# A change to a kernel

A Trainium2 kernel in raw Bass. Each change is traced through the code before it is run; then its result is given, and at the end why.

## The inputs

From the reference program:

~~~python
kernel_name = 'mk_metaformer_d1_conv_nhwc256_r4_9af472'
~~~

The reference program's inputs, by name, type and shape:

~~~text
x: float32 [2, 32, 32, 64]
L0_conv_W_prep: float32 [64, 1280]
L0_conv_b_prep: float32 [1280]
L0_conv_intrinsic: float32 [8, 15, 15, 65]
L0_conv_W_fin: float32 [256, 64]
L0_conv_b_fin: float32 [64]
L0_ffn_Wr: float32 [64, 8]
L0_ffn_br: float32 [8]
L0_ffn_ln_g: float32 [8, 64]
L0_ffn_ln_b: float32 [8, 64]
L0_ffn_W1: float32 [8, 64, 256]
L0_ffn_b1: float32 [8, 256]
L0_ffn_W2: float32 [8, 256, 64]
L0_ffn_b2: float32 [8, 64]
~~~

## The kernel

This version passes the check below. Parts that the changes do not touch are left out, as marked.

~~~python
import math
from contextlib import ExitStack
import concourse.bass as bass
from concourse import mybir
F32 = mybir.dt.float32
F32R = mybir.dt.float32r
I32 = mybir.dt.int32
BF16 = mybir.dt.bfloat16
ALU = mybir.AluOpType
ACT = mybir.ActivationFunctionType
AX = mybir.AxisListType
P = 128
C = 64
NH, HD = 8, 32
WH = 8
WT = WH * WH
NW = 32
NPAIR = NW // 2
NG = NPAIR // 4
TOK = NW * WT
SIDE = 2 * WH - 1
NREL = SIDE * SIDE
NE, HID = 8, 256
EPS_C, EPS_T, EPS_S = 1e-6, 1e-5, 1e-5
QN, Q, K_, KM, V = range(5)
LAG = 16
SLOT = 8
# ... lines 28 to 41 left out
    plan += [(("v", 0), 6, 1), (("v", 1), 7, 1), (("score", 0), 0, 1), (("score", 1), 1, 1)]
    plan += [(("s", tile), 2 + tile % 4, 1) for tile in range(16)]
    for step in range(LAG + NG * 4 + 2):
        plan += [(u, b, r) for u, b, r in pe_steps(step)]
    return plan
def at_step(j, lag):
    return 4 * j + lag + (1 if j >= 2 and (7 if j == 2 else 8) <= lag < 16 else 0) \
        - (1 if j == 3 and lag == 5 else 0)
def pe_steps(t):
    s = []
    if t < NPAIR:
        if t % 2 == 0:
            s += [(("score", t), 0, 1), (("score", t + 1), 1, 1)] if t else []
            if t + 2 < NPAIR:
                s += [(("v", t + 2), 6, 1), (("v", t + 3), 7, 1)]
    if 1 <= t <= NPAIR:
        s.append((("o", t - 1), 2 + (t - 1) % 2, 1))
    def late(lag, *uses):
        return [((use[0], j) + use[1:], bank, 1) for j in range(NG) if t == at_step(j, lag) for use, bank in uses]
    u = t - LAG
    if u < 0:
        return s + late(5, (("ss",), 4)) + late(9, (("on", 0), 5), (("on", 1), 3)) + late(6, (("st",), 5)) \
            + late(10, (("y",), 4)) + late(13, (("x2",), 6)) + late(14, (("lg",), 7))
    if u < 4 * NG:
        s += [(("h", 4 * u + k), k, 1) for k in range(4)]
    s += late(9, (("on", 0), 6))
    if 1 <= u <= 4 * NG:
        s.append((("e", u - 1), 4 + (u - 1) % 2, 1))
    return s + late(9, (("on", 1), 7)) + late(13, (("x2",), 6)) + late(14, (("lg",), 6 if t == at_step(1, 14) else 7)) \
        + late(10, (("y",), 6)) + late(5, (("ss",), 6)) + late(6, (("st",), 7)) + late(16, (("gt",), 7)) \
        + late(LAG + 5, (("out",), 7))
def metaformer_kernel(nc, x, W_prep, b_prep, rel, rel0, W_fin, b_fin, Wr, br, ln_g, ln_b, W1, b1,
                      W2, b2, out):
    before, at_fill, at_drain = {}, {}, {}
    fills, drains = [0] * 8, [0] * 8
    open_part = {}
# ... lines 78 to 83 left out
        before[use] = (bank, open_part.pop(bank, drains[bank]))
# ... lines 85 to 87 left out
    with ExitStack() as ctx:
        sem = lambda name: ctx.enter_context(nc.semaphore(name))
        bank_filled = [sem(f"bank{b}_filled") for b in range(8)]
        bank_drained = [sem(f"bank{b}_drained") for b in range(8)]
        PS = [ctx.enter_context(nc.psum_tensor(f"PS{b}", [P, 512], F32)) for b in range(8)]
        def filled(*use):
            return bank_filled[at_fill[use][0]], at_fill[use][1]
        def drained(*use):
            return bank_drained[at_drain[use][0]], at_drain[use][1]
        base = 16640
        arena = ctx.enter_context(nc.sbuf_tensor("arena", [P, (229344 - base - 512) // 4], F32))
        cursor = [base]
        def sb(name, shape, dt=F32, at=None):
            size = 2 if dt == BF16 else 4
            for n in shape[1:]:
                size *= n
            size = -(-size // 32) * 32
            where = at if at is not None else cursor
            t = nc.alloc_sbuf_tensor_at(name, shape, dt, offset=where[0])
            where[0] += size
            return t
        XR = sb("XR", [P, NPAIR, C])
        W2s = sb("W2s", [P, 16, C])
        XF = sb("XF", [P, NW, WT])
        XC = sb("XC", [P, TOK])
        WV = sb("WV", [P, 256])
        WF = sb("WF", [P, 2, C])
        W1E = sb("W1E", [P, 4 * HID])
        IDN = sb("IDN", [P, P])
        CEN = sb("CEN", [P, P])
        BFB = sb("BFB", [P, C])
        ONES2 = sb("ONES2", [P, 32])
        TRI = sb("TRI", [P, NE, NE], BF16)
        BP = sb("BP", [P, 10])
# ... lines 122 to 124 left out
        LNG = sb("LNG", [P, NE])
        LNB = sb("LNB", [P, NE])
        BRB = sb("BRB", [P, NE])
        WRs = sb("WRs", [P, NE])
        WRR = sb("WRR", [P, 2, NE], F32R)
        MV = sb("MV", [P, NPAIR, 2])
        RZ = sb("RZ", [P, 3, NG, 4])
        NHALF = sb("NHALF", [P, 32])
        BNS = sb("BNS", [P, 4, 6])
        S2 = sb("S2", [P, 2])
        SEL = sb("SEL", [P, 2, P])
# ... lines 136 to 138 left out
        SCN = sb("SCN", [P, NPAIR, 2, 4, WT])
        sq_at = [cursor[0]]
        SQ = sb("SQ", [P, NPAIR, 512])
        y_at = [cursor[0]]
        Y = sb("Y", [P, SLOT, 8, P])
        late = [cursor[0]]
        TMG = sb("TMG", [P, 16, 512])
        WS = sb("WS", [C, 1024], at=sq_at)
        WT_ = sb("WT_", [P, 4, 2, 2, C], at=sq_at)
        REL = sb("REL", [P, 2, 2, NREL], at=sq_at)
        RB = sb("RB", [P, NREL], at=sq_at)
        TAM = sb("TAM", [P, SLOT, SIDE, SIDE], at=sq_at)
        BPS = sb("BPS", [P, SLOT], at=sq_at)
        VE = sb("VE", [P, NPAIR], at=sq_at)
        RS = sb("RS", [P, NPAIR], at=sq_at)
        RA = sb("RA", [P, NPAIR], at=sq_at)
        BNX = sb("BNX", [P, NPAIR, 6], at=sq_at)
        WARM = sb("WARM", [P, 1], at=sq_at)
        RN = nc.alloc_sbuf_tensor_at("RN", [P, 4], F32, offset=rn_at)
        NB = sb("NB", [P, NPAIR], at=sq_at)
        AT = sb("AT", [P, SLOT, C], at=sq_at)
        XM = sb("XM", [P, NW], at=sq_at)
        HOP = [sb(f"HOP{n}", [P, 512], at=sq_at) for n in range(2)]
        assert sq_at[0] <= y_at[0]
        GB = nc.alloc_sbuf_tensor_at("GB", [P, 2, 4, 512], F32, offset=scn_at[0])
        OR = sb("OR", [P, 8, 4, 2, HD + 1], at=late)
        ON = sb("ON", [P, 4, 2, 4, HD], at=late)
        ONT = sb("ONT", [P, 4, 2, P], at=late)
        VA = sb("VA", [P, 4, 4, 2], at=late)
        VB = sb("VB", [P, 4, 4, 2], at=late)
        RSC = sb("RSC", [P, 4, 4, 2], at=late)
        PX = sb("PX", [P, 4, NE], at=late)
        M1 = sb("M1", [P, 4], at=late)
        AR = sb("AR", [P, 4, NE], at=late)
        PG = [sb(f"PG{n}", [P, NE, 4], at=late) for n in range(2)]
        SR = [sb(f"SR{n}", [P, 512], at=late) for n in range(3)]
        SSB = sb("SSB", [P, 512], at=late)
        LG = sb("LG", [P, 4, NE], at=late)
        PR = sb("PR", [P, 4, NE], at=late)
        Z2 = sb("Z2", [P, 4, 2, C], at=late)
        CG = sb("CG", [P, 4, NE, NE], at=late)
        CE = sb("CE", [P, 4, NE, NE], BF16, at=late)
        cursor[0] = max(cursor[0], late[0])
        BV = [sb(f"BV{n}", [P, 2, 4, 2, HD + 1]) for n in range(4)]
        early, w_at = [cursor[0]], [cursor[0]]
        XN = sb("XN", [P, NPAIR, 2, C], at=early)
        TAN = sb("TAN", [P, SLOT, SIDE, SIDE], at=early)
        TNT = TMG
# ... lines 187 to 191 left out
        HR = [sb(f"HR{n}", [P, 512], at=y_at) for n in range(8)]
        GT = [sb(f"GT{n}", [4 * NE, P], at=y_at) for n in range(2)]
        AC = [sb(f"AC{n}", [P, 512], at=y_at) for n in range(2)]
        GM = sb("GM", [P, 512], at=y_at)
        gates = nc.dram_tensor("gates", [NG, 4, 2, 512], F32).ap()
        moved = nc.dram_tensor("moved", [2, WT * NW, 256], F32).ap()
# ... lines 198 to 201 left out
        lnb_in = sem("lnb_in")
        b1_in = sem("b1_in")
        reln_in = sem("reln_in")
        relm_in = sem("relm_in")
        rel0_in = sem("rel0_in")
        small_in = sem("small_in")
        moved_out = [sem(f"moved_out{half}") for half in range(2)]
        hop_added = sem("hop_added")
        moved_in = sem("moved_in")
        w1r_in = sem("w1r_in")
        result_out = sem("result_out")
        dve_step = sem("dve_step")
        pool_step = sem("pool_step")
# ... lines 215 to 228 left out
        on_ready = sem("on_ready")
        rsc_ready = sem("rsc_ready")
# ... lines 231 to 242 left out
        sqp_ready = sem("sqp_ready")
        w1h_ready = sem("w1h_ready")
        w1l_ready = sem("w1l_ready")
        gate_done = sem("gate_done")
        xb_ready = sem("xb_ready")
        N_SMALL = 9
        N_MOVED = 16 * 16
        def twice(x):
            return x.unsqueeze(1).to_broadcast([P, 2, C])
        block = ctx.enter_context(nc.Block())
        @block.sync
        def _(sp):
            for j in range(2):
                sp.dma_start(XR[:, 4 * j:4 * j + 4, :], x[:, 4 * j:4 * j + 4, :]).then_inc(x_in[j], 16)
            sp.dma_start(WS[:, :], W_prep[:, 0:V * 256]).then_inc(wprep_in, 16)
            sp.dma_start(REL[:, 1, :, :], rel[:, 1, :, :]).then_inc(relm_in, 16)
            sp.dma_start(REL[:, 0, :, :], rel[:, 0, :, :]).then_inc(reln_in, 16)
            for r in range(2):
                sp.dma_start(WV[C * r:C * r + C, :], W_prep[:, V * 256:]).then_inc(wv_in, 16)
            for r in range(2):
                sp.dma_start(W1E[C * r:C * r + C, :].rearrange("p (e h) -> p e h", e=4),
                             W1[:, 4 * r:4 * r + 4, :]).then_inc(w1e_in, 16)
            sp.dma_start(B1[:, :], b1).then_inc(b1_in, 16)
            for dst, src in ((B2[:, :], b2), (LNG[0:C, :], ln_g), (LNG[C:P, :], ln_g),
                             (BFB[:, :], b_fin.partition_broadcast(P)),
                             (BRB[:, :], br.partition_broadcast(P)), (WRs[0:C, :], Wr), (WRs[C:P, :], Wr),
                             (WF[:, :, :], W_fin), (W2s[:, :, :], W2)):
                sp.dma_start(dst, src).then_inc(small_in, 16)
            for d in range(2):
                sp.dma_start(W1R[d * C:d * C + C, :, :], W1).then_inc(w1r_in, 16)
            for tile in range(16):
                sp.wait_ge(*drained("m", tile))
                sp.dma_start(moved.rearrange("g n f -> n g f")[P * tile:P * tile + P, :, :],
                             TMG[:, tile, :].rearrange("p (g f) -> p g f", g=2)).then_inc(moved_out[tile // 8], 16)
            rows = moved.rearrange("g (i w) f -> (g i) w f", w=NW)
            for half in range(2):
                sp.wait_ge(moved_out[half], 16 * 8)
                for k in range(4):
                    for g in range(2):
                        lo = C * g + HD * half
                        sp.dma_start(SCN[lo:lo + HD, 4 * k:4 * k + 4, :, :, :].rearrange("p t b h o -> p (t b h o)"),
                                     rows[lo:lo + HD, 8 * k:8 * k + 8, :].rearrange("p w f -> p (w f)")).then_inc(moved_in, 16)
            def send_gates(j):
                sp.wait_ge(*drained("gt", j))
                if j >= 2:
                    sp.wait_ge(*drained("e", 4 * j - 5))
                sp.dma_start(gates[j].rearrange("a d (q n) -> (a d q) n", q=4), GT[j % 2][:, :]).then_inc(gt_out, 16)
                sp.wait_ge(gt_out, 16 * (j + 1))
                for ep in range(4):
                    if j:
                        sp.wait_ge(gates_in[ep], 32 * j)
                    for d in range(2):
                        sp.dma_start(GB[C * d:C * d + C, j % 2, ep, :],
                                     gates[j, ep, d].partition_broadcast(C)).then_inc(gates_in[ep], 16)
            def send_result(j):
                sp.wait_ge(*drained("out", j))
                sp.dma_start(out[:, 4 * j:4 * j + 4, :], XR[:, 4 * j:4 * j + 4, :]).then_inc(result_out, 16)
            send_gates(0)
            for j in range(1, NG):
                send_gates(j)
                send_result(j - 1)
            send_result(NG - 1)
            sp.wait_ge(result_out, 16 * NG)
        HOPS = (1, 4, 7, 10)
        @block.gpsimd
        def _(pool):
            n = [0]
            def step(ins):
                n[0] += 1
                ins.then_inc(pool_step, 1)
                pool.wait_ge(pool_step, n[0])
# ... lines 314 to 316 left out
            G = nc.gpsimd
# ... lines 318 to 320 left out
            step(pool.memset(CEN[C:P, C:P], -1.0 / WT))
            pool.tensor_tensor(CEN[:, :], CEN[:, :], IDN[:, :], ALU.add).then_inc(consts_ready, 1)
            pool.wait_ge(bp_in, 16)
            G.tensor_scalar(BPS[:, :], BP[:, 0:SLOT], 1.0 / C, None, ALU.mult).then_inc(bps_ready, 1)
            step(pool.memset(NHALF[:, :], -0.5))
            step(G.tensor_tensor(S2[:, :], IDN[:, 0:2], IDN[:, HD:HD + 2], ALU.add))
            for h in range(2, 4):
                step(G.tensor_tensor(S2[:, :], S2[:, :], IDN[:, HD * h:HD * h + 2], ALU.add))
            G.tensor_scalar(SEL[:, :, :], S2[:, :].unsqueeze(2).to_broadcast([P, 2, P]), 1.0 / C, None,
                            ALU.mult).then_inc(sel_ready, 1)
            for part, cols in enumerate((slice(0, 8), slice(8, NPAIR))):
                pool.wait_ge(mvx_ready, part + 1)
# ... lines 333 to 406 left out
            def begin(*use):
                bank, count = before[use]
                if count:
                    pe.wait_ge(bank_drained[bank], count)
                return PS[bank]
            def end(ins, *use):
                ins.then_inc(bank_filled[at_fill[use][0]], 1)
            def shift_bias():
                for r in range(2):
                    begin("b1", r)
                for e in range(4):
                    for c in range(2):
                        for r in range(2):
                            rows = slice(C * r, C * r + C)
                            m = nc.tensor.matmul(PS[4 + r][:, 2 * e + c:2 * e + c + 1],
                                                 W1E[rows, e * HID + c * P:e * HID + c * P + P],
                                                 LNB[rows, 4 * r + e:4 * r + e + 1], start=True, stop=True)
                            if (e, c) == (3, 1):
                                end(m, "b1", r)
            def weights():
                begin("wt")
                weight_bias(6, SLOT)
                warm(7)
                pe.wait_ge(wprep_in, 16)
                weight_products(6, SLOT).then_inc(km_ready, 1)
            def weight_bias(lo, hi):
                nc.tensor.matmul(PS[6][:, C * lo:C * hi], IDN[:, :], BPS[:, lo:hi].unsqueeze(2).to_broadcast([P, hi - lo, C]),
                                 start=True, stop=False)
            def weight_products(lo, hi):
                ps = PS[6]
                for n_ in range(lo, hi):
                    m = nc.tensor.matmul(ps[:, n_ * C:n_ * C + C], WS[:, n_ * P:n_ * P + P], CEN[0:C, 0:C],
                                         start=False, stop=(n_ in (5, 7)))
                return m
            def warm(times):
                for _ in range(times):
                    nc.tensor.matmul(PS[7][:, 0:P], IDN[:, :], IDN[:, :], start=True, stop=True)
# ... lines 444 to 461 left out
            def products():
                for g in range(2):
                    for h in range(4):
                        rows = slice(HD * h, HD * h + HD)
                        ps = begin("a", h) if g == 0 else PS[4 + h]
                        m = nc.tensor.matmul(ps[:, g * C:g * C + C], WT_[rows, Q, g, :, :].rearrange("p d c -> p (d c)"),
                                             WT_[rows, K_, g, 0, :], start=True, stop=True)
                        if g == 1:
                            end(m, "a", h)
# ... lines 471 to 497 left out
            def turned(tile):
                pe.wait_ge(*drained("n", tile))
                ps = begin("s", tile)
                for h in range(4):
                    m = nc.tensor.transpose(ps[:, h * P:h * P + P], TNT[:, tile, h * P:h * P + P], IDN[:, :])
                end(m, "s", tile)
            def values(t):
                for a in range(2):
                    begin("v", t + a)
                for b in range(2):
                    for g in range(2):
                        for a in range(2):
                            rows = slice(C * a, C * a + C)
                            lo = (2 * (t + a) + b) * WT
                            m = nc.tensor.matmul(PS[6 + a][C * g:C * g + C, b * P:b * P + P], XC[rows, lo:lo + WT],
                                                 WV[rows, g * P:g * P + P], start=True, stop=True)
                            if b + g == 2:
                                end(m, "v", t + a)
# ... lines 516 to 584 left out
            def weighted(t):
                pe.wait_ge(*drained("score", t))
                pe.wait_ge(*drained("v", t))
                ps = begin("o", t)
                for h in range(4):
                    for b in range(2):
                        dst = ps[b * C:b * C + C, h * 66:h * 66 + 66]
                        m = nc.tensor.matmul(dst, SR[t % 3][:, (2 * h + b) * C:(2 * h + b) * C + C],
                                             BV[t % 4][:, b, h, :, :].rearrange("p g d -> p (g d)"),
                                             start=True, stop=True)
                end(m, "o", t)
            def squares(j):
                pe.wait_ge(sq_ready, 2 * j + 2)
                pe.wait_ge(sqp_ready, 2 * j + 2)
                ps = begin("ss", j)
                for q in range(4):
                    m = nc.tensor.matmul(ps[32 * q:32 * q + 32, :], ONES2[:, :], SQ[:, 4 * j + q, :],
                                         start=True, stop=True)
                end(m, "ss", j)
            def hidden(n):
                u, r = divmod(n, 4)
                j, ep = divmod(u, 4)
                c, d = divmod(r, 2)
                col = (2 * ep + d) * HID + c * P
                ps = begin("h", n)
                nc.tensor.matmul(ps[:, :], W1H[:, col:col + P], X2[:, j * 512:j * 512 + 512], start=True, stop=False)
                end(nc.tensor.matmul(ps[:, :], W1L[:, col:col + P], X2[:, j * 512:j * 512 + 512],
                                     start=False, stop=True), "h", n)
            def down(u):
                ep = u % 4
                ps = begin("e", u)
                for c in range(2):
                    pe.wait_ge(*drained("h", 4 * u + 2 * c))
                    pe.wait_ge(*drained("h", 4 * u + 2 * c + 1))
                    for d in range(2):
                        m = nc.tensor.matmul(ps[d * C:d * C + C, :], W2s[:, 2 * (2 * ep + d) + c, :],
                                             HR[(4 * u + 2 * c + d) % 8][:, :], start=(c == 0), stop=(c == 1),
                                             skip_group_check=True)
                end(m, "e", u)
# ... lines 624 to 716 left out
        def copy_table(engine, copy, kind, h):
            engine.wait_ge(*filled(kind, h))
            bank = before[(kind, h)][0]
            src = PS[bank][:, 0:2 * NREL].rearrange("p (g r) -> p g r", g=2)
            if kind == "tn":
                src = src[:, :, ::-1]
            if kind == "tn":
                dst = TAN[:, 2 * h:2 * h + 2, :, :].rearrange("p g y x -> p g (y x)")
            else:
                dst = TAM[:, :, :, :].rearrange("p (g h) y x -> p g h (y x)", g=2)[:, :, h, :]
            copy(dst, src).then_inc(bank_drained[bank], 1)
        def copy_moved(engine, copy, tile):
            b = before[("m", tile)][0]
            engine.wait_ge(*filled("m", tile))
            copy(TMG[:, tile, :], PS[b][:, :]).then_inc(bank_drained[b], 1)
        def store_turn(engine, copy, tile):
            b = before[("n", tile)][0]
            engine.wait_ge(*filled("n", tile))
            copy(TNT[:, tile, :], PS[b][:, :]).then_inc(bank_drained[b], 1)
        def store_keys(engine, copy, n):
            part, slot = divmod(n, SLOT)
            bank = before[("yk", n)][0]
            engine.wait_ge(*filled("yk", n))
            copy(Y[:, slot, 4 * part:4 * part + 4, :].rearrange("p k o -> p (k o)"), PS[bank][:, :])\
                .then_inc(bank_drained[bank], 1)
        @block.scalar
        def _(act):
            A = nc.scalar.activation
# ... lines 745 to 754 left out
            def act_copy(dst, src):
                return A(dst, src, ACT.Copy)
            act.wait_ge(km_ready, 1)
            def weight_copies(lo, hi):
                for d in range(2):
                    last = A(WT_[:, lo:hi, :, d, :], PS[6][:, P * lo:P * hi].rearrange("p (k g c) -> p k g c", g=2, c=C),
                             ACT.Copy)
                return last
            weight_copies(KM, KM + 1).then_inc(wt_ready, 1)
            def normalised(part, qs):
                act.wait_ge(rx_ready, part)
                for q in qs:
                    last = A(XN[:, q, :, :], twice(XR[:, q, :]), ACT.Identity, scale=RS[:, q:q + 1], bias=NB[:, q:q + 1])
                last.then_inc(xn2_ready, 1)
# ... lines 769 to 772 left out
            for j in (1, 0):
                b = before[("xt", j)][0]
                act.wait_ge(*filled("xt", j))
                A(XF[:, 8 * j:8 * j + 8, :].rearrange("p w o -> p (w o)"), PS[b][:, :], ACT.Copy,
                  bias=1.0).then_inc(bank_drained[b], 1)
            act.wait_ge(*filled("wt"))
            weight_copies(QN, KM).then_inc(bank_drained[6], 1)
            for tile in range(0, 16, 2):
                copy_moved(act, act_copy, tile)
# ... lines 782 to 784 left out
                if tile == 8:
                    for h in range(4):
                        act.wait_ge(*filled("a", h))
                        A(AT[:, :, :].rearrange("p (g h) c -> p g h c", g=2)[:, :, h, :],
                          PS[4 + h][:, 0:P].rearrange("p (g c) -> p g c", g=2),
                          ACT.Copy).then_inc(bank_drained[4 + h], 1)
            act.wait_ge(small_in, 16 * N_SMALL)
            A(WRR[:, 0, :], WRs[:, :], ACT.Copy).then_inc(wrh_ready, 1)
            def high_weights(e):
                A(W1H[:, e * HID:e * HID + HID], W1R[:, e, :], ACT.Copy,
                  scale=LNG[:, e:e + 1]).then_inc(w1h_ready, 1)
            act.wait_ge(w1r_in, 32)
            for j in (2, 3):
                act.wait_ge(*filled("xt", j))
            for m in range(8):
                store_keys(act, act_copy, 2 * m)
                if m % 2:
                    high_weights(m // 2)
            for half in range(2):
                act.wait_ge(moved_out[half], 16 * 8)
            for m in range(8):
                store_turn(act, act_copy, 2 * m)
                if m % 2:
                    high_weights(4 + m // 2)
            def value_copies(tv):
                if tv < 4:
                    act.wait_ge(bv_zeroed, tv + 1)
                else:
                    act.wait_ge(*filled("o", tv - 4))
                b = 6 + tv % 2
                act.wait_ge(*filled("v", tv))
                for g in range(2):
                    last = A(BV[tv % 4][g * C:g * C + C, :, :, g, 0:HD].rearrange("p b h d -> p (b h) d"),
                             PS[b][g * C:g * C + C, 0:256].rearrange("p (n d) -> p n d", d=HD), ACT.Copy)
                last.then_inc(bank_drained[b], 1)
            value_copies(0)
            value_copies(1)
            for k in range(4):
# ... lines 823 to 825 left out
                act.wait_ge(*filled("s", HOPS[k]))
                A(HOP[k % 2][:, :], PS[b][:, :], ACT.Copy).then_inc(bank_drained[b], 1)
            def hidden_act(n):
                u, r = divmod(n, 4)
                ep = u % 4
                c, d = divmod(r, 2)
                col = 2 * (2 * ep + d) + c
                act.wait_ge(*filled("h", n))
                if n >= 8:
                    act.wait_ge(*filled("e", u - 2))
                b = n % 4
                A(HR[n % 8][:, :], PS[b][:, :], ACT.Gelu, bias=B1P[:, col:col + 1]).then_inc(bank_drained[b], 1)
            def high_half(t):
                for j in range(NG):
                    if t == at_step(j, 13):
                        act.wait_ge(*filled("x2", j))
                        b = before[("x2", j)][0]
                        A(X2[:, 512 * j:512 * j + 512], PS[b][:, :], ACT.Copy).then_inc(x2hi_ready, 1)
            def output_transposed(t):
                for j in range(NG):
                    if t != at_step(j, 9):
                        continue
                    for half in range(2):
                        act.wait_ge(*filled("on", j, half))
                        b = before[("on", j, half)][0]
                        if half == 0 and j >= 1:
                            act.wait_ge(*filled("y", j - 1))
                        A(ONT[:, 2 * half:2 * half + 2, :, :].rearrange("p q g o -> p (q g o)"), PS[b][:, :],
                          ACT.Copy).then_inc(bank_drained[b], 1)
            def sums_copied(j):
                if j >= 1:
                    act.wait_ge(*filled("st", j - 1))
                act.wait_ge(*filled("ss", j))
                b = before[("ss", j)][0]
                A(SSB[:, :], PS[b][:, :], ACT.Copy).then_inc(bank_drained[b], 1)
            def tokens_normalised(j):
                act.wait_ge(rz_ready, 2 * j + 1)
                for q in range(4):
                    last = A(Z2[:, q, :, :], twice(XR[:, 4 * j + q, :]), ACT.Identity, scale=RZ[:, 0, j, q:q + 1],
                             bias=RN[:, q:q + 1])
                last.then_inc(z2_ready, 1)
            def router_tanh(j):
                act.wait_ge(arg_ready, j + 1)
                A(PX[:, :, :], AR[:, :, :], ACT.Tanh).then_inc(tanh_ready, 1)
            for t in range(LAG + 4 * NG + 1):
# ... lines 871 to 873 left out
                if 1 <= t <= NPAIR:
                    a = t - 1
                    if a >= 8:
                        act.wait_ge(on_ready, a - 7)
                    act.wait_ge(*filled("o", a))
                    A(OR[:, a % 8, :, :, :].rearrange("p h w d -> p (h w d)"), PS[2 + a % 2][:, 0:264],
                      ACT.Copy).then_inc(bank_drained[2 + a % 2], 1)
                if t in (5, 9, 13):
                    sums_copied((t - 5) // 4)
                if t < LAG:
                    output_transposed(t)
                    high_half(t)
                if t < NPAIR and t % 2 == 0:
                    act.wait_ge(*drained("score", t))
                    A(SQ[:, t, :], SR[t % 3][:, :], ACT.Square).then_inc(sq_ready, 1)
                u = t - LAG
                if 0 <= u < 4 * NG:
                    if u == 0:
                        act.wait_ge(*filled("score", NPAIR - 1))
                        act.wait_ge(*drained("b1", 0))
                        act.wait_ge(*drained("b1", 1))
# ... lines 895 to 906 left out
        def _(dve):
            n = [0]
            def step(ins):
                n[0] += 1
                ins.then_inc(dve_step, 1)
                dve.wait_ge(dve_step, n[0])
            V_ = nc.vector
            def moments(xin, j):
                for q in range(4):
                    last = V_.bn_stats(BNS[:, q, :], xin[:, q, :])
                step(last)
                for q in range(4):
                    last = V_.bn_aggr(MV[:, 4 * j + q, :], BNS[:, q, :])
                return last
# ... lines 921 to 929 left out
            def normalised(part, qs):
                dve.wait_ge(rs_ready, part)
                for q in qs:
                    last = V_.scalar_tensor_tensor(out=XN[:, q, :, :], in0=twice(XR[:, q, :]), scalar=MV[:, q, 0:1],
                                                   in1=RS[:, q:q + 1].unsqueeze(2).to_broadcast([P, 2, C]),
                                                   op0=ALU.subtract, op1=ALU.mult)
                last.then_inc(xn_ready, 1)
# ... lines 937 to 941 left out
            for j in (3, 2):
                b = before[("xt", j)][0]
                dve.wait_ge(*filled("xt", j))
                V_.tensor_scalar(XF[:, 8 * j:8 * j + 8, :].rearrange("p w o -> p (w o)"), PS[b][:, :], 1.0, None,
                                 ALU.add).then_inc(bank_drained[b], 1)
            def window_sums(j):
                dve.wait_ge(*drained("xt", j))
                V_.tensor_reduce(XM[:, 8 * j:8 * j + 8], XF[:, 8 * j:8 * j + 8, :], AX.X, ALU.add).then_inc(xm_ready, 1)
            for tile in range(1, 16, 2):
                copy_moved(dve, V_.tensor_copy, tile)
# ... lines 952 to 955 left out
            def low_weights(e):
                dve.wait_ge(w1h_ready, e + 1)
                cols = slice(e * HID, e * HID + HID)
                V_.scalar_tensor_tensor(out=W1L[:, cols], in0=W1R[:, e, :], scalar=LNG[:, e:e + 1],
                                        in1=W1H[:, cols].bitcast(F32), op0=ALU.mult,
                                        op1=ALU.subtract).then_inc(w1l_ready, 1)
# ... lines 962 to 964 left out
                    low_weights(m // 2 - 1)
            dve.wait_ge(b1_in, 16)
            for r in range(2):
                dve.wait_ge(*filled("b1", r))
                V_.tensor_tensor(B1P[:, 8 * r:8 * r + 8], PS[4 + r][:, 0:8], B1[:, 8 * r:8 * r + 8],
                                 ALU.add).then_inc(bank_drained[4 + r], 1)
            for half in range(2):
                dve.wait_ge(moved_out[half], 16 * 8)
            for m in range(8):
                store_turn(dve, V_.tensor_copy, 2 * m + 1)
                if m % 2 == 0:
                    low_weights(3 + m // 2)
            low_weights(7)
            dve.wait_ge(moved_in, N_MOVED)
            for tile in range(16):
                if tile in HOPS:
# ... lines 981 to 984 left out
                V_.tensor_tensor(part, PS[b][:, :].rearrange("p (h u w) -> p w h u", h=4, u=4), part,
                                 ALU.add).then_inc(bank_drained[b], 1)
            dve.wait_ge(*drained("s", 12))
            dve.wait_ge(*drained("s", 13))
            dve.wait_ge(*drained("s", 14))
            dve.wait_ge(*drained("s", 15))
            dve.wait_ge(hop_added, 4)
            def inverse_root(y, v, work):
                guess = 0x5F3759DF + 0.5 * math.log2(WT - 1) * 2.0 ** 23
                step(V_.tensor_scalar(y.bitcast(I32), v.bitcast(I32), -0.5, guess, ALU.mult, ALU.add))
                for n_ in range(3):
                    step(V_.scalar_tensor_tensor(out=work, in0=y, scalar=-0.5 / (WT - 1), in1=y, op0=ALU.mult,
                                                 op1=ALU.mult))
                    step(V_.tensor_tensor(work, work, v, ALU.mult))
                    last = V_.scalar_tensor_tensor(out=y, in0=work, scalar=1.5, in1=y, op0=ALU.add, op1=ALU.mult)
                    if n_ < 2:
                        step(last)
                return last
            def score_variance(t):
                for j in range(NG):
                    if t != at_step(j, 7):
                        continue
                    q0 = (4 * j) % 8
                    flat = lambda m: m[:, :, :, :].rearrange("p q h g -> p (q h g)")
                    dve.wait_ge(*drained("o", 4 * j + 3))
                    sums = OR[:, q0:q0 + 4, :, :, HD].rearrange("p q h w -> p q (h w)")
                    step(V_.scalar_tensor_tensor(out=VA[:, :, :, :].rearrange("p q h w -> p q (h w)"), in0=sums,
                                                 scalar=-1.0 / WT, in1=sums, op0=ALU.mult, op1=ALU.mult))
                    dve.wait_ge(*filled("st", j))
                    b = before[("st", j)][0]
                    ss = PS[b][:, :].rearrange("p (h q r) -> p q h r", h=4, q=4)[:, :, :, 0:2]
                    V_.tensor_tensor(VB[:, :, :, :], ss, VA[:, :, :, :], ALU.add).then_inc(bank_drained[b], 1)
                    dve.wait_ge(*drained("st", j))
                    step(V_.tensor_scalar(flat(VB), flat(VB), 0.0, EPS_S * (WT - 1), ALU.max, ALU.add))
                    if j >= 1:
                        dve.wait_ge(on_ready, 4 * j)
                    inverse_root(flat(RSC), flat(VB), flat(VA)).then_inc(rsc_ready, 1)
                    dve.wait_ge(rsc_ready, j + 1)
            def logits(j):
                dve.wait_ge(*filled("lg", j))
                b = before[("lg", j)][0]
                parts = PS[b][:, 0:64].rearrange("p (q k e) -> p q k e", q=4, k=2)
                step(V_.tensor_copy(LG[:, :, :], parts[:, :, 0, :]))
                V_.tensor_tensor(LG[:, :, :], LG[:, :, :], parts[:, :, 1, :], ALU.add)\
                    .then_inc(bank_drained[b], 1)
                dve.wait_ge(*drained("lg", j))
                dve.wait_ge(rz_ready, 2 * j + 2)
                step(V_.tensor_tensor(LG[:, :, :], LG[:, :, :],
                                      RZ[:, 2, j, :].unsqueeze(2).to_broadcast([P, 4, NE]), ALU.mult))
                step(V_.tensor_tensor(LG[:, :, :], LG[:, :, :],
                                      BRB[:, :].unsqueeze(1).to_broadcast([P, 4, NE]), ALU.add))
                step(V_.tensor_reduce(M1[:, :], LG[:, :, :], AX.X, ALU.max))
                step(V_.tensor_tensor(LG[:, :, :], LG[:, :, :], M1[:, :].unsqueeze(2).to_broadcast([P, 4, NE]),
                                      ALU.subtract))
            def router(j):
                other = LG[:, :, :].unsqueeze(2).to_broadcast([P, 4, NE, NE])
                own = LG[:, :, :].unsqueeze(3).to_broadcast([P, 4, NE, NE])
                flat = lambda m: m[:, :, :, :].rearrange("p q e f -> p q (e f)")
                step(V_.tensor_tensor(CG[:, :, :, :], other, own, ALU.subtract))
                step(V_.scalar_tensor_tensor(out=flat(CE), in0=flat(CG), scalar=0.0,
                                             in1=TRI[:, :, :].rearrange("p e f -> p (e f)").unsqueeze(1)
                                             .to_broadcast([P, 4, NE * NE]),
                                             op0=ALU.is_equal, op1=ALU.mult))
                step(V_.scalar_tensor_tensor(out=flat(CG), in0=flat(CG), scalar=0.0, in1=flat(CE),
                                             op0=ALU.is_gt, op1=ALU.add))
                step(V_.tensor_reduce(PR[:, :, :], CG[:, :, :, :], AX.X, ALU.add))
                step(V_.tensor_scalar(PR[:, :, :], PR[:, :, :], 1.5, 0.5, ALU.is_lt, ALU.mult))
                step(V_.tensor_tensor(AR[:, :, :], PR[:, :, :], LG[:, :, :], ALU.mult))
                step(V_.tensor_reduce(M1[:, :], AR[:, :, :], AX.X, ALU.add))
                V_.tensor_tensor(AR[:, :, :], LG[:, :, :], M1[:, :].unsqueeze(2).to_broadcast([P, 4, NE]),
                                 ALU.subtract).then_inc(arg_ready, 1)
            def gate(u):
# ... lines 1057 to 1065 left out
                V_.scalar_tensor_tensor(out=dst[:, :], in0=PS[b][:, :], scalar=B2[:, ep:ep + 1],
                                        in1=GB[:, j % 2, ep, :], op0=ALU.add, op1=ALU.mult).then_inc(bank_drained[b], 1)
                if ep and u < 4 * NG - 1:
                    dve.wait_ge(*drained("e", u))
                    V_.tensor_tensor(AC[j % 2][:, :], AC[j % 2][:, :], GM[:, :], ALU.add).then_inc(gate_done, 1)
            def gate_pair(j):
                dve.wait_ge(tanh_ready, j + 1)
                if j >= 2:
                    dve.wait_ge(*filled("gt", j - 2))
                    dve.wait_ge(gt_out, 16 * (j - 1))
                V_.scalar_tensor_tensor(out=PG[j % 2][:, :, :].rearrange("p e q -> p q e"), in0=PX[:, :, :],
                                        scalar=1.0, in1=PR[:, :, :], op0=ALU.add, op1=ALU.mult).then_inc(gates_ready, 1)
            def gates_turned(j):
                b = before[("gt", j)][0]
                dve.wait_ge(*filled("gt", j))
                V_.tensor_copy(GT[j % 2][:, :], PS[b][0:4 * NE, 0:P]).then_inc(bank_drained[b], 1)
            def residual(j):
                x1 = XR[:, 4 * j:4 * j + 4, :]
                dve.wait_ge(*filled("y", j))
                b = before[("y", j)][0]
                V_.tensor_tensor(x1, PS[b][:, 0:256].rearrange("p (q c) -> p q c", q=4), x1,
                                 ALU.add).then_inc(bank_drained[b], 1)
                dve.wait_ge(*drained("y", j))
                moments(x1, j).then_inc(mv_ready, 1)
            def tokens_normalised(j):
                dve.wait_ge(rz_ready, 2 * j + 1)
                if j >= 1:
                    dve.wait_ge(*filled("x2", j - 1))
                for q in range(4):
                    n_ = 4 * j + q
                    last = V_.scalar_tensor_tensor(out=Z2[:, q, :, :], in0=twice(XR[:, n_, :]), scalar=MV[:, n_, 0:1],
                                                   in1=RZ[:, 0, j, q:q + 1].unsqueeze(2).to_broadcast([P, 2, C]),
                                                   op0=ALU.subtract, op1=ALU.mult)
                last.then_inc(z2_ready, 1)
            def low_half(j):
                dve.wait_ge(x2hi_ready, j + 1)
                lo = X2[C:P, 512 * j:512 * j + 512]
                b = before[("x2", j)][0]
                V_.tensor_tensor(lo, PS[b][C:P, :], lo.bitcast(F32), ALU.subtract).then_inc(bank_drained[b], 1)
            def result(j):
                y = XR[:, 4 * j:4 * j + 4, :]
                dve.wait_ge(*filled("out", j))
                b = before[("out", j)][0]
                parts = PS[b][:, :].rearrange("p (q d c) -> p q d c", q=4, d=2)
                step(V_.tensor_tensor(y, parts[:, :, 0, :], y, ALU.add))
                V_.tensor_tensor(y, parts[:, :, 1, :], y, ALU.add).then_inc(bank_drained[b], 1)
            for t in range(LAG + 4 * NG + 6):
                u = t - LAG - 2
# ... lines 1114 to 1118 left out
                for tv in (t, t + 1) if t < NPAIR and t % 2 == 0 else ():
                    if tv >= 3:
                        dve.wait_ge(*filled("o", tv - 3))
                        dve.wait_ge(sqp_ready if tv % 2 == 0 else sq_ready, (tv - 3) // 2 + 1)
                    dve.wait_ge(*filled("score", tv))
                    V_.tensor_tensor(SR[tv % 3][:, :].rearrange("p (h b o) -> p h b o", h=4, b=2),
                                     PS[tv % 2][:, :].rearrange("p (h b o) -> p h b o", h=4, b=2),
                                     SCN[:, tv, :, :, :].rearrange("p b h o -> p h b o"),
                                     ALU.add).then_inc(bank_drained[tv % 2], 1)
                for j in range(NG):
                    if t == 4 * j + LAG:
                        gate_pair(j)
                for j in range(NG):
                    if t == at_step(j, 13):
                        low_half(j)
                    if t == at_step(j, 11):
                        residual(j)
                    if j and t == at_step(j, 12):
                        tokens_normalised(j)
                for j in range(NG):
                    if t == at_step(j, 14):
                        logits(j)
                        if j >= 2:
                            router(j)
                    if j < 2 and t == 4 * j + 15:
                        router(j)
                for j in range(NG):
                    if t == 4 * j + LAG:
                        gates_turned(j)
                score_variance(t)
def kernel(**inputs):
    import numpy as np
    import concourse.bacc as bacc
    from concourse.bass_utils import run_bass_kernel_spmd
    a = {k: np.asarray(v) for k, v in inputs.items()}
    rel = a["L0_conv_intrinsic"].reshape(2, 4, NREL, 1 + 2 * HD)
    arrays = {
        "x": a["x"].reshape(2, 4, WH, 2, 2, WH, C).transpose(4, 2, 5, 0, 1, 3, 6).reshape(P, NPAIR, C),
        "W_prep": a["L0_conv_W_prep"],
        "b_prep": a["L0_conv_b_prep"].reshape(10, P).T,
        "rel": rel[..., 1:].reshape(2, 4, NREL, 2, HD).transpose(1, 4, 3, 0, 2).reshape(P, 2, 2, NREL),
        "rel0": rel[..., 0].reshape(NH, NREL),
        "W_fin": a["L0_conv_W_fin"].reshape(2, P, C).transpose(1, 0, 2),
        "b_fin": a["L0_conv_b_fin"],
        "Wr": a["L0_ffn_Wr"],
        "br": a["L0_ffn_br"],
        "ln_g": a["L0_ffn_ln_g"].T,
        "ln_b": a["L0_ffn_ln_b"].T,
        "W1": a["L0_ffn_W1"].transpose(1, 0, 2),
        "b1": a["L0_ffn_b1"].reshape(2 * NE, P).T,
        "W2": a["L0_ffn_W2"].reshape(2 * NE, P, C).transpose(1, 0, 2),
        "b2": a["L0_ffn_b2"].reshape(4, P).T,
    }
    arrays = {k: np.ascontiguousarray(v) for k, v in arrays.items()}
    nc = bacc.Bacc("TRN2", target_bir_lowering=False, num_devices=1)
    args = [nc.dram_tensor(f"in_{k}", v.shape, mybir.dt.from_np(v.dtype), kind="ExternalInput").ap()
            for k, v in arrays.items()]
    out = nc.dram_tensor("out", (P, NPAIR, C), F32, kind="ExternalOutput").ap()
    metaformer_kernel(nc, *args, out)
    r = run_bass_kernel_spmd(nc, [{f"in_{k}": v for k, v in arrays.items()}], core_ids=[0])
    y = np.asarray(r.results[0]["out"]).reshape(2, WH, WH, 2, 4, 2, C)
    return np.ascontiguousarray(y.transpose(3, 4, 1, 5, 0, 2, 6).reshape(2, 32, 32, C))
~~~

## The check

Each version is built for the chip and then run in the instruction-level simulator with its race detector on. The run must end, and the outputs must be finite and agree with the reference within bounds. A version can fail by a data race, a semaphore race, a deadlock, NaN or inf, wrong values, a read of memory that it has not written, or a refusal by the build. The simulator fills memory that was never written with NaN and refuses most reads of bytes that still belong to an earlier tile.

## Change 1, to the kernel above

~~~diff
--- before.py
+++ after.py
@@ -45,8 +45,11 @@
         plan += [(u, b, r) for u, b, r in pe_steps(step)]
     return plan
 def at_step(j, lag):
-    return 4 * j + lag + (1 if j >= 2 and (7 if j == 2 else 8) <= lag < 16 else 0) \
-        - (1 if j == 3 and lag == 5 else 0)
+    if j < 2 or lag >= 16:
+        return 4 * j + lag
+    if j == 2:
+        return 8 + lag + (0 if lag < 6 else 2 if lag < 8 else 1)
+    return 12 + lag + (-1 if lag == 6 else 0 if lag < 8 else 1)
 def pe_steps(t):
     s = []
     if t < NPAIR:
@@ -60,15 +63,15 @@
         return [((use[0], j) + use[1:], bank, 1) for j in range(NG) if t == at_step(j, lag) for use, bank in uses]
     u = t - LAG
     if u < 0:
-        return s + late(5, (("ss",), 4)) + late(9, (("on", 0), 5), (("on", 1), 3)) + late(6, (("st",), 5)) \
-            + late(10, (("y",), 4)) + late(13, (("x2",), 6)) + late(14, (("lg",), 7))
+        return s + late(4, (("ss",), 4)) + late(5, (("st",), 5)) + late(9, (("on", 0), 4), (("on", 1), 3)) \
+            + late(14, (("lg",), 7)) + late(10, (("y",), 4)) + late(13, (("x2",), 6))
     if u < 4 * NG:
         s += [(("h", 4 * u + k), k, 1) for k in range(4)]
     s += late(9, (("on", 0), 6))
     if 1 <= u <= 4 * NG:
         s.append((("e", u - 1), 4 + (u - 1) % 2, 1))
     return s + late(9, (("on", 1), 7)) + late(13, (("x2",), 6)) + late(14, (("lg",), 6 if t == at_step(1, 14) else 7)) \
-        + late(10, (("y",), 6)) + late(5, (("ss",), 6)) + late(6, (("st",), 7)) + late(16, (("gt",), 7)) \
+        + late(10, (("y",), 6)) + late(4, (("ss",), 6)) + late(5, (("st",), 7)) + late(16, (("gt",), 7)) \
         + late(LAG + 5, (("out",), 7))
 def metaformer_kernel(nc, x, W_prep, b_prep, rel, rel0, W_fin, b_fin, Wr, br, ln_g, ln_b, W1, b1,
                       W2, b2, out):
@@ -205,7 +208,7 @@
         relm_in = sem("relm_in")
         rel0_in = sem("rel0_in")
         small_in = sem("small_in")
-        moved_out = [sem(f"moved_out{half}") for half in range(2)]
+        moved_out = sem("moved_out")
         hop_added = sem("hop_added")
         moved_in = sem("moved_in")
         w1r_in = sem("w1r_in")
@@ -246,7 +249,7 @@
         gate_done = sem("gate_done")
         xb_ready = sem("xb_ready")
         N_SMALL = 9
-        N_MOVED = 16 * 16
+        N_MOVED = 16 * 8
         def twice(x):
             return x.unsqueeze(1).to_broadcast([P, 2, C])
         block = ctx.enter_context(nc.Block())
@@ -273,15 +276,12 @@
             for tile in range(16):
                 sp.wait_ge(*drained("m", tile))
                 sp.dma_start(moved.rearrange("g n f -> n g f")[P * tile:P * tile + P, :, :],
-                             TMG[:, tile, :].rearrange("p (g f) -> p g f", g=2)).then_inc(moved_out[tile // 8], 16)
+                             TMG[:, tile, :].rearrange("p (g f) -> p g f", g=2)).then_inc(moved_out, 16)
             rows = moved.rearrange("g (i w) f -> (g i) w f", w=NW)
-            for half in range(2):
-                sp.wait_ge(moved_out[half], 16 * 8)
-                for k in range(4):
-                    for g in range(2):
-                        lo = C * g + HD * half
-                        sp.dma_start(SCN[lo:lo + HD, 4 * k:4 * k + 4, :, :, :].rearrange("p t b h o -> p (t b h o)"),
-                                     rows[lo:lo + HD, 8 * k:8 * k + 8, :].rearrange("p w f -> p (w f)")).then_inc(moved_in, 16)
+            sp.wait_ge(moved_out, 16 * 16)
+            for k in range(NPAIR // 2):
+                sp.dma_start(SCN[:, 2 * k:2 * k + 2, :, :, :].rearrange("p t b h o -> p (t b h o)"),
+                             rows[:, 4 * k:4 * k + 4, :].rearrange("p w f -> p (w f)")).then_inc(moved_in, 16)
             def send_gates(j):
                 sp.wait_ge(*drained("gt", j))
                 if j >= 2:
@@ -800,8 +800,7 @@
                 store_keys(act, act_copy, 2 * m)
                 if m % 2:
                     high_weights(m // 2)
-            for half in range(2):
-                act.wait_ge(moved_out[half], 16 * 8)
+            act.wait_ge(moved_out, 16 * 16)
             for m in range(8):
                 store_turn(act, act_copy, 2 * m)
                 if m % 2:
@@ -878,8 +877,8 @@
                     act.wait_ge(*filled("o", a))
                     A(OR[:, a % 8, :, :, :].rearrange("p h w d -> p (h w d)"), PS[2 + a % 2][:, 0:264],
                       ACT.Copy).then_inc(bank_drained[2 + a % 2], 1)
-                if t in (5, 9, 13):
-                    sums_copied((t - 5) // 4)
+                if t in (4, 8, 12):
+                    sums_copied((t - 4) // 4)
                 if t < LAG:
                     output_transposed(t)
                     high_half(t)
@@ -968,8 +967,7 @@
                 dve.wait_ge(*filled("b1", r))
                 V_.tensor_tensor(B1P[:, 8 * r:8 * r + 8], PS[4 + r][:, 0:8], B1[:, 8 * r:8 * r + 8],
                                  ALU.add).then_inc(bank_drained[4 + r], 1)
-            for half in range(2):
-                dve.wait_ge(moved_out[half], 16 * 8)
+            dve.wait_ge(moved_out, 16 * 16)
             for m in range(8):
                 store_turn(dve, V_.tensor_copy, 2 * m + 1)
                 if m % 2 == 0:
@@ -989,37 +987,36 @@
             dve.wait_ge(*drained("s", 14))
             dve.wait_ge(*drained("s", 15))
             dve.wait_ge(hop_added, 4)
-            def inverse_root(y, v, work):
+            flat = lambda m: m[:, :, :, :].rearrange("p q h g -> p (q h g)")
+            def newton(n_):
+                y, v, work = flat(RSC), flat(VB), flat(VA)
+                step(V_.scalar_tensor_tensor(out=work, in0=y, scalar=-0.5 / (WT - 1), in1=y, op0=ALU.mult, op1=ALU.mult))
+                step(V_.tensor_tensor(work, work, v, ALU.mult))
+                last = V_.scalar_tensor_tensor(out=y, in0=work, scalar=1.5, in1=y, op0=ALU.add, op1=ALU.mult)
+                if n_ < 2:
+                    step(last)
+                return last
+            def score_variance(j):
+                q0 = (4 * j) % 8
+                dve.wait_ge(*drained("o", 4 * j + 3))
+                sums = OR[:, q0:q0 + 4, :, :, HD].rearrange("p q h w -> p q (h w)")
+                step(V_.scalar_tensor_tensor(out=VA[:, :, :, :].rearrange("p q h w -> p q (h w)"), in0=sums,
+                                             scalar=-1.0 / WT, in1=sums, op0=ALU.mult, op1=ALU.mult))
+                dve.wait_ge(*filled("st", j))
+                b = before[("st", j)][0]
+                ss = PS[b][:, :].rearrange("p (h q r) -> p q h r", h=4, q=4)[:, :, :, 0:2]
+                V_.tensor_tensor(VB[:, :, :, :], ss, VA[:, :, :, :], ALU.add).then_inc(bank_drained[b], 1)
+                dve.wait_ge(*drained("st", j))
+                step(V_.tensor_scalar(flat(VB), flat(VB), 0.0, EPS_S * (WT - 1), ALU.max, ALU.add))
+                if j >= 1:
+                    dve.wait_ge(on_ready, 4 * j)
                 guess = 0x5F3759DF + 0.5 * math.log2(WT - 1) * 2.0 ** 23
-                step(V_.tensor_scalar(y.bitcast(I32), v.bitcast(I32), -0.5, guess, ALU.mult, ALU.add))
-                for n_ in range(3):
-                    step(V_.scalar_tensor_tensor(out=work, in0=y, scalar=-0.5 / (WT - 1), in1=y, op0=ALU.mult,
-                                                 op1=ALU.mult))
-                    step(V_.tensor_tensor(work, work, v, ALU.mult))
-                    last = V_.scalar_tensor_tensor(out=y, in0=work, scalar=1.5, in1=y, op0=ALU.add, op1=ALU.mult)
-                    if n_ < 2:
-                        step(last)
-                return last
-            def score_variance(t):
-                for j in range(NG):
-                    if t != at_step(j, 7):
-                        continue
-                    q0 = (4 * j) % 8
-                    flat = lambda m: m[:, :, :, :].rearrange("p q h g -> p (q h g)")
-                    dve.wait_ge(*drained("o", 4 * j + 3))
-                    sums = OR[:, q0:q0 + 4, :, :, HD].rearrange("p q h w -> p q (h w)")
-                    step(V_.scalar_tensor_tensor(out=VA[:, :, :, :].rearrange("p q h w -> p q (h w)"), in0=sums,
-                                                 scalar=-1.0 / WT, in1=sums, op0=ALU.mult, op1=ALU.mult))
-                    dve.wait_ge(*filled("st", j))
-                    b = before[("st", j)][0]
-                    ss = PS[b][:, :].rearrange("p (h q r) -> p q h r", h=4, q=4)[:, :, :, 0:2]
-                    V_.tensor_tensor(VB[:, :, :, :], ss, VA[:, :, :, :], ALU.add).then_inc(bank_drained[b], 1)
-                    dve.wait_ge(*drained("st", j))
-                    step(V_.tensor_scalar(flat(VB), flat(VB), 0.0, EPS_S * (WT - 1), ALU.max, ALU.add))
-                    if j >= 1:
-                        dve.wait_ge(on_ready, 4 * j)
-                    inverse_root(flat(RSC), flat(VB), flat(VA)).then_inc(rsc_ready, 1)
-                    dve.wait_ge(rsc_ready, j + 1)
+                step(V_.tensor_scalar(flat(RSC).bitcast(I32), flat(VB).bitcast(I32), -0.5, guess, ALU.mult, ALU.add))
+                newton(0)
+            def score_roots(j):
+                newton(1)
+                newton(2).then_inc(rsc_ready, 1)
+                dve.wait_ge(rsc_ready, j + 1)
             def logits(j):
                 dve.wait_ge(*filled("lg", j))
                 b = before[("lg", j)][0]
@@ -1128,11 +1125,18 @@
                 for j in range(NG):
                     if t == 4 * j + LAG:
                         gate_pair(j)
+                for j in range(2):
+                    if t == at_step(j, 15):
+                        router(j)
+                for j in range(NG):
+                    if t == at_step(j, 11):
+                        residual(j)
+                for j in range(NG):
+                    if t == at_step(j, 7):
+                        score_roots(j)
                 for j in range(NG):
                     if t == at_step(j, 13):
                         low_half(j)
-                    if t == at_step(j, 11):
-                        residual(j)
                     if j and t == at_step(j, 12):
                         tokens_normalised(j)
                 for j in range(NG):
@@ -1140,12 +1144,12 @@
                         logits(j)
                         if j >= 2:
                             router(j)
-                    if j < 2 and t == 4 * j + 15:
-                        router(j)
                 for j in range(NG):
                     if t == 4 * j + LAG:
                         gates_turned(j)
-                score_variance(t)
+                for j in range(NG):
+                    if t == at_step(j, 6):
+                        score_variance(j)
 def kernel(**inputs):
     import numpy as np
     import concourse.bacc as bacc
~~~

### Trace

1. Hunks in order.
- `at_step` is rewritten.
- `pe_steps`: `ss` goes from lag 5 to 4, `st` from 6 to 5, early `("on", 0)` from bank 5 to 4, and `lg` is listed before `y`.
- `moved_out` becomes one semaphore.
- `N_MOVED` goes from 256 to 128.
- SP loads SCN in 8 full-partition DMAs.
- ACT and DVE each wait once, for 256, before `store_turn`.
- `sums_copied` runs at t = 4, 8, 12.
- `inverse_root` is split into `newton`, `score_variance` (lag 6) and `score_roots` (lag 7).
- DVE's loop is reordered: router, residual, roots, low_half, tokens, logits, gates, variance.

2. `at_step` by hand, for j = 0, 1, 2, 3.
- Lag 4: 4, 8, 12, 16. Lag 5: 5, 9, 13, 17.
- Lag 6: 6, 10, 16, 17. Lag 7: 7, 11, 17, 19.
- Lag 9: 9, 13, 18, 22. Lag 10: 10, 14, 19, 23. Lag 11: 11, 15, 20, 24.
- Lag 13: 13, 17, 22, 26. Lag 14: 14, 18, 23, 27.

From lag 8 to 15 the values equal the old ones. Every use is listed once: `ss` at 4, 8, 12 comes from the u < 0 branch and 16 from the last return; `st` at 5, 9, 13, then 17.

3. Does the shared `moved_out` let a wait pass early? Sixteen DMAs add 16 each, which is 256, and SP, ACT and DVE all wait for 256. The Trainium skill's DMA page warns that two DMAs in flight on one semaphore can fill a count for each other, but that needs a wait on a partial count. 256 is reachable only when all sixteen have landed. Closed by `sp.wait_ge(moved_out, 16 * 16)`. It also covers WAR on TMG, since TNT is TMG and `store_turn` follows the same wait.

4. SCN shapes. `moved` is [2, 2048, 256], so `rows` is [128, 32, 256]. At k = 0 the destination t 0..1 gives 2·2·4·64 = 1024 elements; the source w 0..3 gives 4·256 = 1024. At k = 3, t 6..7 meets w 12..15, and at k = 7, t 14..15 meets w 28..31. Window w = 2t + b, as before. Eight DMAs add 128 = `N_MOVED`, and `dve.wait_ge(moved_in, N_MOVED)` needs the total. Consistent.

5. Does bank 4 now jam? Its order in the steps is ss(0) t4, ss(1) t8, on0(0) t9, y(0) t10, ss(2) t12, on0(1) t13, y(1) t14, e(0) t17.
- ss(1) is drained by ACT at t = 8 in `sums_copied(1)`, which waits only on st(0) of t = 5.
- on0(0) is drained by ACT at t = 9; y(0) by DVE's `residual` at t = 11, before ss(2).
- ss(2) is drained by ACT at 12, on0(1) at 13, and y(1) by DVE at 15, before e(0).

Each drain sits behind older PE work only.

6. Bank 5 holds st(0) t5, st(1) t9, st(2) t13, then e(1) t18. DVE drains them in `score_variance` at 6, 10 and 16. PE's st(1) now stands before on0(0) at t = 9; SSB was copied by ACT at t = 8, so st(1) needs nothing from the ACT step that waits for `on`. No circle.

7. Are the squares ready by lag 4? `squares(0)` waits for `sq_ready` 2 and `sqp_ready` 2. ACT writes SQ[0] and SQ[2] at t = 0 and 2; odd scores are drained by DVE at even steps, score 3 at t = 2. At t = 4 ACT calls `sums_copied(0)` before its own SQ[4], which ss(0) does not need. For j = 2, SQ 8..11 has its scores drained by DVE at t = 8 and 10, before t = 12. The Pool lines that square the odd ones are left out.

8. Steps 16 to 19, the crowded part. At t = 16 PE has ss(3) in bank 6 (after x2(0), drained by DVE at 13) and gt(0) in bank 7 (after lg(0), drained at 14). At t = 17 come e(0), x2(1) in bank 6 after ss(3) is drained, and st(3) in bank 7 after gt(0) is drained by `gates_turned(0)` at DVE t = 16. The ACT lines that copy ss(3) are left out. At t = 18 on0(2) in bank 6 waits for low_half(1) of DVE t = 17, and on1(2) in bank 7 waits for st(3), drained by variance(3) at the end of DVE t = 17. lg(1) follows on0(2) in bank 6; y(2) at t = 19 follows lg(1).

9. Can DVE at t = 17 stop for ever? `score_roots(2)` comes first and raises `rsc_ready` to 3. `low_half(1)` waits for x2(1), which PE issues at 17 without needing later DVE work. `score_variance(3)` waits for o(15) (ACT t = 16), st(3) (PE t = 17), then `on_ready` 12, which needs Pool to use RSC of j = 2, already released. The bank-7 drain is issued before that `on_ready` wait, so PE at 18 is not held by it. Nothing printed needs DVE t = 18 before Pool's twelfth `on_ready`.

10. Is `on_ready` met by the earlier variance(1), at t = 10 instead of 11? It needs four from RSC(0), released at t = 7. Scores 10 and 11 come before it in the same DVE step, so the scores available to Pool equal those of the old placement. variance(2) stays at 16 with `on_ready` 8.

11. RSC, VA and VB across the split. Order on DVE: variance(0) 6, roots(0) 7, variance(1) 10, roots(1) 11, variance(2) 16, roots(2) 17, variance(3) 17, roots(3) 19. At 17 the roots loop precedes the variance loop, so group 3 does not overwrite group 2's work. Each dependent instruction passes `step`, including `newton(0)` and `newton(1)`, except two that are awaited otherwise: the add into VB carries `bank_drained` and is awaited by `dve.wait_ge(*drained("st", j))`, and `newton(2)` carries `rsc_ready` and is awaited. The guess that overwrites RSC follows the `on_ready` wait. Three iterations remain.

12. Reordered DVE items. Router(0) at 15 and router(1) at 19 follow logits at 14 and 18; gate_pair(0) at 16 reads PR before router(1) rewrites it. Residual never shares a step with low_half. OR is rewritten only after `on_ready`, hence after the variance that read it. SSB lies over TNT bytes, but ss(0) needs SR, which DVE writes only after all `s` drains.

13. Weighing: the engines, operands and tiles are those already used, and no space grows. The riskiest access is st(3) in bank 7 at t = 17, with variance(3) and its `on_ready` 12 behind it; the order of roots before variance and `dve.wait_ge(*filled("st", j))` close it. The remaining risk lies in left-out Pool, PE and ACT loops that might be keyed to an old lag, which would show as a deadlock. The forecast is a pass.

Verdict before the run: it passes the check (chance of passing: 82 in 100).

### Result

The version passed the check.

## Why change 1 passed

A near version deadlocked:

~~~text
DeadlockException: Deadlock detected!
simulate(): machine quiescent with 57 timeline(s) still parked — deadlock:
  core 0 I-1427: parked on SemWait { wait: SyncWait { sync_type: semaphore, id: 113, ant_name: Some("bank5_drained"), wait_mode: sem_ge_imm, wait_value: Some(16), wait_reg: None }, receive_overhead_ns: 29 }
  core 0 I-207: parked on SemWait { wait: SyncWait { sync_type: semaphore, id: 115, ant_name: Some("bank7_drained"), wait_mode: sem_ge_imm, wait_value: Some(17), wait_reg: None }, receive_overhead_ns: 0 }
[cut]
~~~

From that version to this one:

~~~diff
--- before.py
+++ after.py
@@ -50,5 +50,5 @@
     if j == 2:
         return 8 + lag + (0 if lag < 6 else 2 if lag < 8 else 1)
-    return 12 + lag + (0 if lag < 8 else 1)
+    return 12 + lag + (-1 if lag == 6 else 0 if lag < 8 else 1)
 def pe_steps(t):
     s = []
@@ -65,5 +65,5 @@
     if u < 0:
         return s + late(4, (("ss",), 4)) + late(5, (("st",), 5)) + late(9, (("on", 0), 4), (("on", 1), 3)) \
-            + late(14, (("lg",), 7)) + late(10, (("y",), 5)) + late(13, (("x2",), 6))
+            + late(14, (("lg",), 7)) + late(10, (("y",), 4)) + late(13, (("x2",), 6))
     if u < 4 * NG:
         s += [(("h", 4 * u + k), k, 1) for k in range(4)]
~~~

The place most likely to break is the bank for `y`, because DVE meets `residual(1)` before `score_variance(2)`. Here `late(10, (("y",), 4))` puts `y(1)` behind `on0(1)`, which ACT drains at step 13, so PE passes at step 14.

The near version had `late(10, (("y",), 5))`. There `y(1)` at step 14 follows `st(2)` of step 13 in bank 5, and `st(2)` is drained only by `score_variance(2)` at DVE step 16. At step 15 DVE calls `residual(1)`, which waits for `filled("y", 1)`. PE and DVE wait on each other. I-1427 on `bank5_drained` 16 is likely PE at that wait; I-207 on `bank7_drained` 17 is likely SP waiting for `drained("gt", 0)`, a consequence.

The other differing line, `-1 if lag == 6`, moves `score_variance(3)` from step 18 to 17. At 18 it would stand after `logits(1)`, while PE's `lg(1)` stands after `on1(2)`, which needs bank 7 drained of `st(3)`: a second cycle, behind the first and not run by itself.

The rule comes from the code: a bank's drain must not stand, in its engine's program, behind a wait for the next use of that bank or for PE work queued after it. The message confirms the stall.

On a chip. No chip run of this version is shown, and a pass in the simulator leaves that open.

The trace in hindsight. The forecast was right. Step 5 decides it for `y`: ACT drains `on0(1)` at 13 before `y(1)`. Steps 8 and 9 place `score_variance(3)` at 17, though they do not name `logits(1)` at 18 as the wait it must precede. Step 5 is false where `sums_copied(1)` "waits only on st(0)": it also waits for `filled("ss", 1)`; PE issues that earlier in the same order, so nothing breaks. The other counts hold on recount. Steps 7, 8 and 9 rest in part on left-out Pool, PE and ACT lines (odd squares, the copy of `ss(3)`, `on_ready`); the pass settles in the simulator that none of them blocks.

To carry over. When a change moves PSUM uses between banks or shifts drain steps, check for each new pair of neighbours in a bank that the earlier one's drain stands, in its engine's program, before any wait for the later one or for PE work that follows it.
